# A change to a kernel

A Trainium2 kernel in Tile. Each change is traced through the code before it is run; then its result is given, and at the end why.

## The inputs

From the reference program:

~~~python
kernel_name = 'mk_decoder_postln_d2_seqx_r4_3867a3'
~~~

The reference program's inputs, by name, type and shape:

~~~text
x: float32 [4, 512, 512]
ctx_512: float32 [4, 512, 128]
L0_attn_Wq: float32 [512, 512]
L0_attn_bq: float32 [512]
L0_attn_Wk: float32 [512, 512]
L0_attn_bk: float32 [512]
L0_attn_Wv: float32 [512, 512]
L0_attn_bv: float32 [512]
L0_attn_Wo: float32 [512, 512]
L0_attn_bo: float32 [512]
L0_ffn_w_gate: float32 [2048, 512]
L0_ffn_w_up: float32 [2048, 512]
L0_ffn_w_down: float32 [512, 2048]
L1_attn_Wq: float32 [512, 512]
L1_attn_bq: float32 [512]
L1_attn_Wk: float32 [512, 512]
L1_attn_bk: float32 [512]
L1_attn_Wv: float32 [512, 512]
L1_attn_bv: float32 [512]
L1_attn_Wo: float32 [512, 512]
L1_attn_bo: float32 [512]
L1_xattn_Wq: float32 [128, 128]
L1_xattn_Wk: float32 [128, 128]
L1_xattn_gamma_raw: float32 []
L1_ffn_router_w: float32 [16, 512]
L1_ffn_router_bias: float32 [16]
L1_ffn_Wu: float32 [16, 512, 256]
L1_ffn_Wg: float32 [16, 512, 256]
L1_ffn_Wd: float32 [16, 256, 512]
L1_ffn_Su: float32 [1, 512, 512]
L1_ffn_Sg: float32 [1, 512, 512]
L1_ffn_Sd: float32 [1, 512, 512]
~~~

## The kernel

This version passes the check below. Parts that the changes do not touch are left out, as marked.

~~~python
import math
from contextlib import ExitStack, contextmanager, nullcontext
from itertools import chain, count
import numpy as np
import concourse.bass as bass
import concourse.tile as tile
from concourse import mybir
from concourse.bass import ts
from concourse.masks import make_causal_mask, make_identity
from concourse._compat import with_exitstack
F32 = mybir.dt.float32
BF16 = mybir.dt.bfloat16
# ... lines 13 to 15 left out
AX = mybir.AxisListType
PSUM = bass.MemoryType.PSUM
P = 128
B, S, D = 4, 512, 512
NT = S // P
NK = D // P
NE = 16
# ... lines 23 to 30 left out
SYNC = mybir.DependencyInfo(mybir.DependencyClass.Sync, mybir.DependencyReason.DATA)
@with_exitstack
def decoder_kernel(ctx: ExitStack, tc: tile.TileContext, a: dict, out: bass.AP):
    nc = tc.nc
    V, A, G, T = nc.vector, nc.scalar, nc.gpsimd, nc.tensor
    const = ctx.enter_context(tc.tile_pool(name="const", bufs=1))
    small = ctx.enter_context(tc.tile_pool(name="small", bufs=4))
    ps = {}
    @contextmanager
    def psum(pairs, tps, mms):
        with tc.tile_pool(name="ps_sc", bufs=pairs, space=PSUM) as sc, tc.tile_pool(
            name="ps_tp", bufs=tps, space=PSUM
        ) as tp, tc.tile_pool(name="ps_mm", bufs=mms, space=PSUM) as mm:
            ps.update(sc=sc, tp=tp, mm=mm)
            yield
    def psum_pair():
        return ps["sc"].tile([P, 2, 512], F32, tag="sc", name="sc")
    def psum_tp(dt=F32, n=4):
        return ps["tp"].tile([P, n, P], dt, tag="tp", name="tp")
    def psum_mm():
        return ps["mm"].tile([P, 512], F32, tag="mm", name="mm")
    ident = const.tile([P, P], F32, tag="ident", name="ident")
    make_identity(nc, ident)
    ident16 = const.tile([P, P], BF16, tag="ident16", name="ident16")
    make_identity(nc, ident16)
    mask16 = const.tile([P, P], BF16, tag="mask16", name="mask16")
    make_causal_mask(nc, mask16, NEG)
    eps_t = const.tile([P, 1], F32, tag="eps", name="eps_t")
    G.memset(eps_t, LN_EPS)
    ones = const.tile([P, P], F32, tag="ones", name="ones")
    G.memset(ones, 1.0)
    had = const.tile([P, P], F32, tag="had", name="had")
    nc.sync.dma_start(had, a["hadamard"])
    iota_i = const.tile([P, NE], mybir.dt.int32, tag="iotai", name="iota_i")
    G.iota(iota_i, pattern=[[1, NE]], base=0, channel_multiplier=0)
    iota = const.tile([P, NE], F32, tag="iota", name="iota")
    V.tensor_copy(iota, iota_i)
    thr = const.tile([P, B * NT], F32, tag="thr", name="thr")
    ctx_parts = [tc.dram_tile([P, B * S], BF16, name=f"ctx_part{k}") for k in range(3)]
    keys = [tc.dram_tile([P, 8, B * S], BF16, name=f"keys{k}") for k in range(2)]
    X = []
    for b in range(B):
        xb = const.tile([P, NT, D], F32, tag=f"x{b}", name=f"x{b}")
        X.append(xb)
    def load_x(b):
        nc.sync.dma_start(
            X[b], a["x"][ts(b, S), :].rearrange("(t p) d -> p t d", p=P)
        )
    def layernorm(b, x=None):
        x = X[b] if x is None else x
        st = small.tile([P, NT, 6], F32, tag="bst", name="bst")
        mv = small.tile([P, NT, 2], F32, tag="bmv", name="bmv")
        for i in range(NT):
            V.bn_stats(st[:, i, :], x[:, i, :])
            V.bn_aggr(mv[:, i, :], st[:, i, :])
        sd = small.tile([P, NT], F32, tag="bsd", name="bsd")
        A.activation(sd, mv[:, :, 1], AF.Sqrt, bias=eps_t)
        rs = small.tile([P, NT], F32, tag="brs", name="brs")
        V.reciprocal(rs, sd)
        for i in range(NT):
            V.tensor_scalar(
                x[:, i, :], x[:, i, :], mv[:, i, 0:1], rs[:, i : i + 1],
                ALU.subtract, ALU.mult,
            )
    def transposed(b, dst, scale=None):
        for i in range(NT):
            tp = psum_tp()
            for c in range(NK):
                T.transpose(tp[:, c, :], X[b][:, i, ts(c, P)], ident)
            if i % 2:
                A.activation(dst[:, :, ts(i, P)], tp, AF.Copy, scale=scale or 1.0)
            elif scale is None:
                V.tensor_copy(dst[:, :, ts(i, P)], tp)
            else:
                V.tensor_scalar(dst[:, :, ts(i, P)], tp, scale, None, ALU.mult)
# ... lines 106 to 111 stand in the diff
            w = {}
            bias = {}
            for k in "qkvo":
                if k in "qk":
                    bias[k] = wp.tile([P, NK], F32, tag="b" + k, name=pre + "b" + k)
                    nc.scalar.dma_start(bias[k], a[f"{pre}_attn_b{k}"])
                else:
                    bias[k] = wp.tile([P, D], F32, tag="b" + k, name=pre + "b" + k)
                    nc.scalar.dma_start(
                        bias[k], a[f"{pre}_attn_b{k}"].partition_broadcast(P)
                    )
                w[k] = wp.tile([P, NK, D], F32, tag="w" + k, name=pre + "w" + k)
                nc.scalar.dma_start(
                    w[k], a[f"{pre}_attn_W{k}"].rearrange("(c p) o -> p c o", p=P)
# ... lines 126 to 310 stand in the diff
            def call(*args, **kw):
                ins = op(*args, **kw)
                if last:
                    tc.add_manual_dep(ins.ins, last[0].name, ORDER, reason="in_order")
                last[:] = [ins.ins]
            return call
        return pinned(T.matmul), pinned(T.transpose)
    XD, XG, XP = 16, 8, 8
    KPART = (0, 1, 2, 0, 1, 2, 0, 1)
    def split_context(pool):
        for b in range(B):
            ct = pool.tile([P, S], F32, tag="ct", name="ct")
            nc.sync.dma_start(ct, a["ctxT"][:, ts(b, S)])
            G.tensor_scalar(ct, ct, 0.25, None, ALU.mult)
            for k in range(3):
                c = pool.tile([P, S], BF16, tag=f"ct{k}", name=f"ct{k}")
                G.tensor_copy(c, ct)
                nc.sync.dma_start(ctx_parts[k][:, ts(b, S)], c)
                if k < 2:
                    G.tensor_tensor(ct, ct, c, ALU.subtract)
            yield
        for p, k in enumerate(KPART):
            nc.sync.dma_start(
                keys[0][ts(p, XD)], ctx_parts[k].rearrange("(g d) t -> d g t", d=XD)
            )
        one = pool.tile([P, S], BF16, tag="ct0", name="ct0")
        G.memset(one, 1.0)
        for r in range(P // 32):
            nc.sync.dma_start(
                keys[1][32 * r : 32 * r + XD], ctx_parts[2].rearrange("(g d) t -> d g t", d=XD)
            )
            for b in range(B):
                nc.sync.dma_start(
                    keys[1][32 * r + XD : 32 * (r + 1), :, ts(b, S)],
                    one[:XD].unsqueeze(1).to_broadcast([XD, XG, S]),
                )
        yield
    def cross_attention(background):
        HD, NG, NJ, NP = XD, XG, 4, XP
        multiply, transpose = in_order()
        with tc.tile_pool(name="ck", bufs=1) as kp, tc.tile_pool(
            name="cx", bufs=2
        ) as xp, tc.tile_pool(name="cpt", bufs=3) as pt, tc.tile_pool(
            name="co", bufs=2
        ) as po:
            zero = kp.tile([P, D], F32, tag="zero", name="zero")
            G.memset(zero, 0.0)
            KS, KL, VA, XL = [], [], [], []
            for k in range(2):
                KS.append(kp.tile([P, NG, S], BF16, tag=f"ks{k}", name=f"ks{k}"))
                KL.append(kp.tile([P, NG, S], BF16, tag=f"kl{k}", name=f"kl{k}"))
                t = kp.tile([P, NT, NG, 32], F32, tag=f"va{k}", name=f"va{k}")
                V.memset(t, 1.0)
                VA.append(t)
            for k in range(3):
                t = kp.tile([P, NT, NJ, 32], BF16, tag=f"xl{k}", name=f"xl{k}")
                V.memset(t, 0.0)
                XL.append(t)
            def load(b):
                nc.sync.dma_start(KS[b % 2], keys[0][:, :, ts(b, S)])
                nc.sync.dma_start(KL[b % 2], keys[1][:, :, ts(b, S)])
                cv = xp.tile([P, NT, P], F32, tag="cv", name="cv")
                nc.sync.dma_start(
                    cv, a["ctx"][ts(b, S), :].rearrange("(t p) d -> p t d", p=P)
                )
                G.tensor_copy(
                    VA[b % 2][:, :, :, :HD], cv.rearrange("p t (g e) -> p t g e", e=HD)
                )
            def mine(n):
                b, g = divmod(n, NG)
                return X[b][:, :, g * NJ * HD : (g + 1) * NJ * HD].rearrange(
                    "p i (j e) -> p i j e", e=HD
                )
            XS, QS, QL, NM = {}, {}, {}, {}
            def split(n):
                b, g = divmod(n, NG)
                if g == 0:
                    load(b)
                xs = XS[n] = xp.tile([P, NT, NJ, NP, HD], BF16, tag="xs", name="xs")
                QS[n] = xp.tile([P, NJ, NT, P], BF16, tag="qs", name="qs", bufs=4)
                rest = xp.tile([P, NT, NJ, HD], F32, tag="rest", name="rest")
                src = mine(n)
                for k, (lo, hi) in enumerate(((0, 3), (3, 6), (6, 8))):
                    for p in range(lo, hi):
                        G.tensor_copy(xs[:, :, :, p, :], src if p == lo else xs[:, :, :, lo, :])
                    if k < 2:
                        G.tensor_tensor(rest, src, xs[:, :, :, lo, :], ALU.subtract)
                        src = rest
                G.tensor_copy(XL[n % 3][:, :, :, :HD], xs[:, :, :, NP - 1, :])
            def turn(n, h):
                tp = psum_tp(BF16, 8)
                for k in range(8):
                    j, i = divmod(k, NT)
                    transpose(
                        tp[:, k, :], XS[n][:, i, 2 * h + j].rearrange("p k e -> p (k e)"), ident16
                    )
                A.copy(QS[n][:, 2 * h : 2 * h + 2], tp.rearrange("p (j i) t -> p j i t", i=NT))
            def maxima(n, i, h):
                b, g = divmod(n, NG)
                if i == h == 0:
                    NM[n] = po.tile([P, NT, NJ], F32, tag="nm", name="nm")
                sc = psum_pair()
                for j in range(2):
                    multiply(
                        sc[:, j, :], QS[n][:, 2 * h + j, i, :], KS[b % 2][:, g, :],
                        start=True, stop=True,
                    )
                V.tensor_reduce(
                    NM[n][:, i, 2 * h : 2 * h + 2], sc, AX.X, ALU.max, negate=True
                )
                if i == NT - 1 and h:
                    nm, xl = NM[n], XL[n % 3]
                    V.tensor_copy(xl[:, :, :, HD], nm)
                    V.tensor_tensor(nm, nm, xl[:, :, :, HD], ALU.subtract)
                    V.tensor_copy(xl[:, :, :, HD + 1], nm)
                    V.tensor_tensor(xl[:, :, :, HD + 2], nm, xl[:, :, :, HD + 1], ALU.subtract)
            def least(n):
                tp = psum_tp(BF16)
                for i in range(NT):
                    transpose(
                        tp[:, i, :], XL[n % 3][:, i].rearrange("p j e -> p (j e)"), ident16
                    )
                ql = QL[n] = xp.tile([P, NT * P], BF16, tag="ql", name="ql")
                A.copy(ql, tp.rearrange("p i t -> p (i t)"))
            def softmax(n, kb):
                b, g = divmod(n, NG)
                p = pt.tile([P, NJ, S], F32, tag="p", name="p")
                sc = [psum_pair() for _ in range(NJ // 2)]
                for j in range(NJ):
                    multiply(
                        sc[j // 2][:, j % 2, :], KS[b % 2][:, g, ts(kb, P)],
                        QS[n][:, j].rearrange("p i t -> p (i t)"), start=True, stop=False,
                    )
                for j in range(NJ):
                    rows = slice(32 * j, 32 * (j + 1))
                    multiply(
                        sc[j // 2][:, j % 2, :], KL[b % 2][rows, g, ts(kb, P)], QL[n][rows],
                        start=False, stop=True,
                    )
                for h in range(NJ // 2):
                    A.activation(p[:, 2 * h : 2 * h + 2, :], sc[h], AF.Exp)
                return p
            def values(n, kb, o, p):
                b, g = divmod(n, NG)
                for j in range(NJ):
                    multiply(
                        o[32 * j : 32 * (j + 1), :], VA[b % 2][:, kb, g, :], p[:, j, :],
                        start=(kb == 0), stop=(kb == NT - 1),
                    )
            def finish(n, o):
                b, g = divmod(n, NG)
                oT = po.tile([P, S], F32, tag="oT", name="oT")
                A.copy(oT, o)
                yield
                tp = psum_tp()
                for i in range(NT):
                    transpose(tp[:, i, :], oT[:, ts(i, P)], ident)
                tv = tp.rearrange("p i (j e) -> p i j e", e=32)
                ri = small.tile([P, NT, NJ], F32, tag="ri", name="ri")
                V.reciprocal(ri, tv[:, :, :, HD])
                oc = po.tile([P, NT, NJ, HD], F32, tag="oc", name="oc")
                V.tensor_tensor(
                    oc, tv[:, :, :, :HD],
                    ri.unsqueeze(3).to_broadcast([P, NT, NJ, HD]), ALU.mult,
                )
                G.tensor_tensor(mine(n), oc, mine(n), ALU.add)
                if g == NG - 1:
                    layernorm(b)
            total = B * NG
# ... lines 480 to 484 left out
            for t in range(NT * total + 7):
                (n, i), k, v = divmod(t, NT), t - 5, t - 6
                if n < total:
                    maxima(n, i, 0)
                late, p = p, softmax(*divmod(k, NT)) if 0 <= k < NT * total else None
                if late:
                    if v % NT == 0:
                        o = psum_mm()
                    values(*divmod(v, NT), o, late)
                    if v % NT == NT - 1:
                        end = finish(v // NT, o)
                        next(end)
                if n < total:
                    maxima(n, i, 1)
                if i == 0 and 0 < n <= total:
                    least(n - 1)
                elif i in (1, 2) and n + 1 < total:
                    turn(n + 1, i - 1)
                elif i == 3:
                    next(end, None) if end else None
                    if n + 2 < total:
                        split(n + 2)
                if t > 2 * NT:
                    background()
                if i == 0 and 0 < n <= NS:
                    nc.sync.dma_start(
                        xs[ts(n - 1, LS * P), :].rearrange("(j p) d -> p j d", p=P),
                        zero.unsqueeze(1).to_broadcast([P, LS, D]),
                    )
            next(end, None)
    def ternary(pool, stage, name, rows, cols):
        src = a[name].rearrange("(c p) o -> p c o", p=P)
        nc_, step = rows // P, 1024
        q = pool.tile([P, nc_, cols], BF16, tag=name, name=name + "_q")
        if cols >= step:
            pieces = [(slice(c, c + 1), ts(h, step)) for c in range(nc_) for h in range(cols // step)]
        else:
            k = step // cols
            pieces = [(slice(c, c + k), slice(0, cols)) for c in range(0, nc_, k)]
        def load(p):
            shape = src[:, p[0], p[1]].shape
            w = stage.tile(list(shape), F32, tag="w", name="w")
            nc.sync.dma_start(w, src[:, p[0], p[1]])
            return w
        def steps():
            part = small.tile([P, len(pieces)], F32, tag="wpart", name="wpart")
            for n, p in enumerate(pieces):
                V.tensor_reduce(
                    part[:, n : n + 1], load(p), AX.XY, ALU.add, apply_absolute_value=True
                )
                yield
            tot = small.tile([P, 1], F32, tag="wtot", name="wtot")
            V.tensor_reduce(tot, part, AX.X, ALU.add)
            yield
            ps = psum_tp().rearrange("p n t -> p (n t)")
            T.matmul(ps[:, :1], ones, tot, start=True, stop=True)
            V.tensor_scalar(mean, ps[:, :1], 1.0 / (rows * cols), Q_EPS, ALU.mult, ALU.max)
            inv = small.tile([P, 1], F32, tag="winv", name="winv")
            V.reciprocal(inv, mean)
            for p in pieces:
                w = load(p)
                V.tensor_scalar(w, w, inv, MAGIC, ALU.mult, ALU.add)
                V.tensor_scalar(w, w, MAGIC - 1.0, MAGIC + 1.0, ALU.max, ALU.min)
                A.activation(q[:, p[0], p[1]], w, AF.Copy, bias=-MAGIC)
                yield
        mean = pool.tile([P, 1], F32, tag=name + "m", name=name + "_m")
        return q, mean, steps()
    def ffn0(gate, up, down):
        NC, H = NF // P, NF // 2
        c2 = float(np.float32(1.0 / np.sqrt(NF)))
        with tc.tile_pool(name="fx", bufs=2) as xp, tc.tile_pool(
            name="fh", bufs=3
        ) as hp, tc.tile_pool(name="fy", bufs=3) as yp:
            (wg, mg, _), (wu, mu, _), (wd, md, _) = gate, up, down
            pe, dve, act, pool = ({} for _ in range(4))
# ... lines 560 to 565 left out
            def multiply(*args, **kw):
                then(pe, T.matmul(*args, **kw))
            def transpose(*args):
                then(pe, T.transpose(*args))
            def act_copy(*args):
                then(act, A.copy(*args))
            def act_fn(*args, **kw):
                then(act, A.activation(*args, **kw))
            def g(op, *args):
                then(pool, getattr(G, op)(*args))
            def part(t):
                return X[t // NT][:, t % NT, :]
            state = [{} for _ in range(B * NT)]
            def scales(m, r, c):
                v("tensor_scalar", m, m, c, Q_EPS, ALU.mult, ALU.max)
                v("reciprocal", r, m)
                v("tensor_scalar", r, r, 128.0, c, ALU.mult, ALU.mult)
            def largest(t):
                d = state[t]
                m = small.tile([P, 1], F32, tag="qm", name="qm")
                v("tensor_reduce", m, part(t), AX.X, ALU.max, True)
                d["r"] = small.tile([P, 1], F32, tag="qr", name="qr")
                scales(m, d["r"], 1.0)
                for k, w in (("sg", mg), ("su", mu)):
                    d[k] = small.tile([P, 1], F32, tag=k, name=k)
                    g("tensor_scalar", d[k], m, w, 1.0 / 128.0, ALU.mult, ALU.mult)
            def integers(t):
                d = state[t]
                tq = xp.tile([P, D], F32, tag="t", name="t")
                d["xq"] = xp.tile([P, D], BF16, tag="xq", name="xq")
                v("tensor_scalar", tq, part(t), d["r"], MAGIC, ALU.mult, ALU.add)
                v("tensor_scalar", d["xq"], tq, MAGIC, 127.0, ALU.subtract, ALU.min)
            def turned(t):
                d = state[t]
                tp = psum_tp(BF16)
                for c in range(NK):
                    transpose(tp[:, c, :], d["xq"][:, ts(c, P)], ident16)
                d["xqT"] = xp.tile([P, NK, P], BF16, tag="xqT", name="xqT")
                act_copy(d["xqT"], tp)
            def first(t, f):
# ... lines 606 to 638 left out
            def level(t, n, half, on):
                d = state[t]
                src, dst = (d["y"], d["z"]) if n % 2 == 0 else (d["z"], d["y"])
                src, dst = (
# ... lines 643 to 651 left out
            def largest2(t):
# ... lines 653 to 657 left out
                d["sd"] = small.tile([P, 1], F32, tag="sd", name="sd")
# ... lines 659 to 679 left out
            def residual(t):
                d, x, (b, i) = state[t], part(t), divmod(t, NT)
                v("scalar_tensor_tensor", x, d["pd"], d["sd"], x, ALU.mult, ALU.add)
                if i == 0:
                    d["mv"] = small.tile([P, NT, 2], F32, tag="bmv", name="bmv")
                else:
                    d["mv"] = state[t - 1]["mv"]
                st = small.tile([P, 6], F32, tag="bst1", name="bst1")
                v("bn_stats", st, x)
                v("bn_aggr", d["mv"][:, i, :], st)
                if i == NT - 1:
                    sd = small.tile([P, NT], F32, tag="bsd", name="bsd")
                    act_fn(sd, d["mv"][:, :, 1], AF.Sqrt, bias=eps_t)
                    d["rs"] = sd
            def normalized(t):
                d = state[t]
                rs = small.tile([P, NT], F32, tag="brs", name="brs")
# ... lines 697 to 703 left out
            total = B * NT
            def at(q, behind, work, *args):
# ... lines 706 to 745 left out
        def tile(self, b, i):
            if self.b != b:
                self.b = b
                cT = self.pool.tile([P, S], F32, tag="scT", name="scT")
                nc.sync.dma_start(cT, a["ctxT"][:, ts(b, S)])
                self.qk = []
                for k in range(2):
                    ps = psum_tp().rearrange("p n t -> p (n t)")
                    T.matmul(ps, self.w[k], cT, start=True, stop=True)
                    t = self.pool.tile([P, S], F32, tag=f"sqk{k}", name=f"sqk{k}")
                    V.tensor_copy(t, ps)
                    self.qk.append(t)
            ps = psum_tp().rearrange("p n t -> p (n t)")
            T.matmul(ps, self.qk[0][:, ts(i, P)], self.qk[1], start=True, stop=True)
            s = self.pool.tile([P, S], F32, tag="sim", name="sim")
            A.activation(s, ps, AF.Copy, scale=float(np.float32(1.0 / (math.sqrt(32.0) * 4))))
            return s
# ... lines 763 to 797 left out
    NBP = NS * LS
    def experts(xs, ys):
        with tc.tile_pool(name="mx", bufs=1) as xp:
# ... lines 801 to 816 left out
            G.affine_select(
                lower, ones16, pattern=[[1, P]], compare_op=ALU.is_gt, fill=0.0,
                base=0, channel_multiplier=-1,
# ... lines 820 to 827 left out
            xT = []
            def route(b):
                pr = psum_mm()
# ... lines 831 to 841 left out
                nm = small.tile([P, NT], F32, tag="rm", name="rm")
# ... lines 843 to 874 left out
            def shared(b, acc):
                for half in range(2):
                    h = xp.tile([P, F // P, S], F32, tag="sh", name="sh", bufs=2)
                    for f in range(F // P):
                        col = ts(half * (F // P) + f, P)
                        pp = psum_pair()
# ... lines 881 to 889 left out
                    for k in range(NT // 2):
                        po = psum_pair()
# ... lines 892 to 902 left out
            with tc.tile_pool(name="sims3", bufs=1) as sp, tc.tile_pool(name="adj", bufs=2) as ap:
# ... lines 904 to 909 left out
                rest = sp.tile([P, 1], F32, tag="rest", name="rest")
# ... lines 911 to 941 left out
            first = xp.tile([P, NE], F32, tag="first", name="first")
            V.tensor_tensor(first, end, nb, ALU.subtract)
            V.tensor_scalar(first, first, float(P), None, ALU.mult)
            row = xp.tile([P, TT, NE], F32, tag="row", name="row")
# ... lines 946 to 968 left out
            new = xp.tile([1, NBP], F32, tag="new", name="new")
# ... lines 970 to 985 left out
            with tc.tile_pool(name="mw", bufs=1) as wp, tc.tile_pool(name="mh", bufs=3) as hp:
# ... lines 987 to 989 left out
                for k in range(LS):
                    for s in range(NS):
# ... lines 992 to 1010 left out
                        for e in sent:
                            tc.add_manual_dep(d.ins, e.ins.name, SYNC, reason="all rows are there")
# ... lines 1013 to 1017 left out
                        pp = psum_pair()
# ... lines 1019 to 1058 left out
    def selecting(batches, pool, before=()):
# ... lines 1060 to 1064 left out
    with tc.tile_pool(name="sims", bufs=1) as mp:
        selection, background = selecting((0, 1), mp, split_context(mp))
# ... lines 1067 to 1070 left out
    with tc.tile_pool(name="tern", bufs=1) as qp:
        with tc.tile_pool(name="tst", bufs=2) as sp, psum(3, 1, 1):
# ... lines 1073 to 1084 left out
    with tc.tile_pool(name="sims2", bufs=1) as mp:
        selection, background = selecting((2, 3), mp)
# ... lines 1087 to 1092 left out
def _laid_out(i):
# ... lines 1094 to 1097 left out
    for n in ("L0_attn", "L1_attn"):
        for k in "qkvo":
            m[f"{n}_W{k}"] = c(i[f"{n}_W{k}"].T)
            bias = i[f"{n}_b{k}"]
# ... lines 1102 to 1132 left out
~~~

## The check

Each version is built for the chip and then run in the instruction-level simulator with its race detector on. The run must end, and the outputs must be finite and agree with the reference within bounds. A version can fail by a data race, a semaphore race, a deadlock, NaN or inf, wrong values, a read of memory that it has not written, or a refusal by the build. The simulator fills memory that was never written with NaN and refuses most reads of bytes that still belong to an earlier tile. Tile gives a tile its slot at its first write; tiles of one tag take their slots in the order in which the code first writes them, while other ready work may be reordered; a deadlock over slots is found when the kernel is built.

## Change 1, to the kernel above

~~~diff
--- before.py
+++ after.py
@@ -106,6 +106,7 @@
     def self_attention(pre, first, background=lambda: None):
         HD, NG, NJ = 32, 4, 4
         scale = 1.0 / math.sqrt(HD)
+        multiply, transpose = T.matmul, T.transpose
         with tc.tile_pool(name=pre + "w", bufs=1) as wp, tc.tile_pool(
             name=pre + "qkv", bufs=2
         ) as qp, tc.tile_pool(name=pre + "o", bufs=2) as po:
@@ -126,185 +127,211 @@
                 )
             pick = wp.tile([P, NJ, P], BF16, tag="pick", name="pick")
             G.memset(pick, 0.0)
+            spread = wp.tile([P, P], BF16, tag="spread", name="spread")
+            G.memset(spread, 0.0)
             for r in range(NJ):
                 G.memset(pick[32 * r : 32 * r + 3, r, :], 1.0)
+                G.memset(spread[32 * r : 32 * r + 6, 32 * r : 32 * (r + 1)], 1.0)
+                G.memset(spread[32 * r : 32 * r + 3, 32 * r : 32 * (r + 1)], 0.0)
             PM = []
             VA = []
             for k in range(2):
                 t = wp.tile([P, NT, NJ, 32], BF16, tag=f"pm{k}", name=f"pm{k}")
                 G.memset(t, 0.0)
                 PM.append(t)
-                t = wp.tile([P, NT, 4 * NG, 2 * HD], F32, tag=f"va{k}", name=f"va{k}")
-                G.memset(t, 1.0)
+                t = wp.tile([P, NT, 4 * NG, HD], F32, tag=f"va{k}", name=f"va{k}")
                 VA.append(t)
-            def project(b):
-                xt = wp.tile([P, NK, S], F32, tag="xt", name="xt")
+            XT, Q, K, ST, SUM, NM, O = {}, {}, {}, {}, {}, {}, {}
+            def load(b):
+                XT[b] = qp.tile([P, NK, S], F32, tag="xt", name="xt")
                 if first:
                     nc.sync.dma_start(
-                        xt, a["xT"][:, ts(b, S)].rearrange("(c p) t -> p c t", p=P)
+                        XT[b], a["xT"][:, ts(b, S)].rearrange("(c p) t -> p c t", p=P)
                     )
                     load_x(b)
-                else:
-                    transposed(b, xt)
-                G.tensor_tensor(
-                    X[b], X[b], bias["o"].unsqueeze(1).to_broadcast([P, NT, D]), ALU.add
-                )
-                qT = qp.tile([P, NK, S], F32, tag="qT", name="qT")
-                kT = qp.tile([P, NK, S], F32, tag="kT", name="kT")
-                va = VA[b % 2]
-                for f in range(NK):
-                    pp = psum_pair()
-                    for j, k in enumerate("qk"):
-                        for c in range(NK):
-                            T.matmul(
-                                pp[:, j, :], w[k][:, c, ts(f, P)], xt[:, c, :],
-                                start=(c == 0), stop=(c == NK - 1),
-                            )
-                    V.tensor_scalar(
-                        qT[:, f, :], pp[:, 0, :], bias["q"][:, f : f + 1], scale,
-                        ALU.add, ALU.mult,
-                    )
-                    A.activation(
-                        kT[:, f, :], pp[:, 1, :], AF.Identity, bias=bias["k"][:, f : f + 1]
-                    )
-                    pv = psum_mm()
+            def turned(b, i):
+                if not first:
+                    tp = psum_tp()
                     for c in range(NK):
-                        T.matmul(
-                            pv, xt[:, c, ts(f, P)], w["v"][:, c, :],
+                        transpose(tp[:, c, :], X[b][:, i, ts(c, P)], ident)
+                    A.copy(XT[b][:, :, ts(i, P)], tp)
+                G.tensor_tensor(X[b][:, i, :], X[b][:, i, :], bias["o"], ALU.add)
+            def project(b, f, k):
+                xt = XT[b]
+                if k == "q" and f == 0:
+                    Q[b] = qp.tile([P, NK, S], F32, tag="qT", name="qT")
+                    K[b] = qp.tile([P, NK, S], F32, tag="kT", name="kT")
+                pp = psum_mm()
+                for c in range(NK):
+                    if k == "v":
+                        multiply(
+                            pp, xt[:, c, ts(f, P)], w[k][:, c, :],
                             start=(c == 0), stop=(c == NK - 1),
                         )
+                    else:
+                        multiply(
+                            pp, w[k][:, c, ts(f, P)], xt[:, c, :],
+                            start=(c == 0), stop=(c == NK - 1),
+                        )
+                if k == "q":
+                    V.tensor_scalar(
+                        Q[b][:, f, :], pp, bias["q"][:, f : f + 1], scale, ALU.add, ALU.mult
+                    )
+                elif k == "k":
+                    A.activation(K[b][:, f, :], pp, AF.Identity, bias=bias["k"][:, f : f + 1])
+                else:
                     V.tensor_tensor(
-                        va[:, f, :, :HD], pv.rearrange("p (h e) -> p h e", e=HD),
+                        VA[b % 2][:, f], pp.rearrange("p (h e) -> p h e", e=HD),
                         bias["v"].rearrange("p (h e) -> p h e", e=HD), ALU.add,
                     )
-                    yield qT, kT, va
-            def maxima(g, i, qkv, nm):
-                qT, kT, _ = qkv
-                n = (i + 1) * P
+            def maxima(n, i):
+                b, g = divmod(n, NG)
+                if n not in ST:
+                    ST[n] = po.tile([P, NT, 2, NJ], F32, tag="st", name="st")
+                    SUM[n] = po.tile([P, NT, NJ], F32, tag="sum", name="sum")
+                st = ST[n]
+                m = i + 1
                 sc = [psum_pair() for _ in range(NJ // 2)]
+                at = [sc[r // 2][:, r % 2, : m * P] for r in range(NJ)]
                 for r in range(NJ):
                     rows = slice(HD * r, HD * (r + 1))
-                    T.matmul(
-                        sc[r // 2][:, r % 2, :n], qT[rows, g, ts(i, P)], kT[rows, g, :n],
+                    multiply(
+                        at[r], Q[b][rows, g, ts(i, P)], K[b][rows, g, : m * P],
                         start=True, stop=False,
                     )
                 for r in range(NJ):
-                    T.matmul(
-                        sc[r // 2][:, r % 2, n - P : n], ident16, mask16,
-                        start=False, stop=True,
-                    )
+                    multiply(at[r][:, i * P :], ident16, mask16, start=False, stop=True)
                 for h in range(NJ // 2):
                     V.tensor_reduce(
-                        nm[:, i, 2 * h : 2 * h + 2], sc[h][:, :, :n], AX.X, ALU.max, negate=True
-                    )
-            def parts(g, nm):
-                pm = PM[g % 2]
-                rest = po.tile([P, NT, NJ], F32, tag="rest", name="rest")
-                V.tensor_copy(pm[:, :, :, 0], nm)
-                V.tensor_tensor(rest, nm, pm[:, :, :, 0], ALU.subtract)
-                V.tensor_copy(pm[:, :, :, 1], rest)
-                V.tensor_tensor(pm[:, :, :, 2], rest, pm[:, :, :, 1], ALU.subtract)
+                        st[:, i, 0, 2 * h : 2 * h + 2], sc[h][:, :, : m * P], AX.X, ALU.max,
+                        negate=True,
+                    )
+                for r in range(NJ):
+                    e = po.tile([P, m * P], BF16, tag="e", name="e")
+                    A.activation(
+                        e, at[r], AF.Exp, bias=st[:, i, 0, r : r + 1],
+                        accum_out=SUM[n][:, i, r : r + 1],
+                    )
+            def parts(n):
+                st, pm = ST[n], PM[n % 2]
+                V.reciprocal(st[:, :, 1, :], SUM[n])
+                to = [
+                    pm[:, :, :, k : k + 6].rearrange("p i j (k c) -> p i k j c", c=3)[..., 0]
+                    for k in range(3)
+                ]
+                rest = po.tile([P, NT, 2, NJ], F32, tag="rest", name="rest")
+                V.tensor_copy(to[0], st)
+                V.tensor_tensor(rest, st, to[0], ALU.subtract)
+                V.tensor_copy(to[1], rest)
+                V.tensor_tensor(to[2], rest, to[1], ALU.subtract)
+            def least(n):
                 tp = psum_tp(BF16)
                 for i in range(NT):
-                    T.transpose(tp[:, i, :], pm[:, i].rearrange("p j e -> p (j e)"), ident16)
-                nmT = po.tile([P, S], BF16, tag="nmT", name="nmT")
-                A.copy(nmT, tp.rearrange("p i t -> p (i t)"))
-                return nmT
-            def softmax(g, kb, qkv, nmT):
-                qT, kT, _ = qkv
+                    transpose(
+                        tp[:, i, :], PM[n % 2][:, i].rearrange("p j e -> p (j e)"), ident16
+                    )
+                NM[n] = po.tile([P, S], BF16, tag="nmT", name="nmT")
+                A.copy(NM[n], tp.rearrange("p i t -> p (i t)"))
+            PR = {}
+            def softmax(n, kb):
+                b, g = divmod(n, NG)
                 q = slice(kb * P, S)
-                n = S - kb * P
-                p = po.tile([P, NJ, n], F32, tag=f"p{kb}", name=f"p{kb}", bufs=1)
+                m = S - kb * P
+                p = PR[n, kb] = po.tile(
+                    [P, NJ, m], F32, tag=f"p{kb}", name=f"p{kb}", bufs=2 if kb == 2 else 1
+                )
                 sc = [psum_pair() for _ in range(NJ // 2)]
+                at = [sc[r // 2][:, r % 2, :m] for r in range(NJ)]
                 for r in range(NJ):
                     rows = slice(HD * r, HD * (r + 1))
-                    T.matmul(
-                        sc[r // 2][:, r % 2, :n], kT[rows, g, ts(kb, P)], qT[rows, g, q],
-                        start=True, stop=False,
+                    multiply(
+                        at[r], K[b][rows, g, ts(kb, P)], Q[b][rows, g, q], start=True, stop=False
                     )
                 for r in range(NJ):
-                    T.matmul(
-                        sc[r // 2][:, r % 2, :n], pick[:, r, :], nmT[:, q],
-                        start=False, stop=False,
-                    )
+                    multiply(at[r], pick[:, r, :], NM[n][:, q], start=False, stop=False)
                 for r in range(NJ):
-                    T.matmul(sc[r // 2][:, r % 2, :P], mask16, ident16, start=False, stop=True)
+                    multiply(at[r][:, :P], mask16, ident16, start=False, stop=True)
                 for h in range(NJ // 2):
-                    A.activation(p[:, 2 * h : 2 * h + 2, :], sc[h][:, :, :n], AF.Exp)
-                return p
-            def values(g, o, pr, va, kbs):
-                for kb in kbs:
+                    heads = p[:, 2 * h : 2 * h + 2, :]
+                    A.activation(heads, sc[h][:, :, :m], AF.Exp)
+            def values(n):
+                b, g = divmod(n, NG)
+                o = psum_pair()
+                for kb in range(NT):
                     for j in range(NJ):
-                        cols = slice(64 * (j % 2), 64 * (j % 2 + 1))
-                        T.matmul(
-                            o[cols, j // 2, kb * P :], va[:, kb, NJ * g + j, :], pr[kb][:, j, :],
-                            start=(kb == 0), stop=(kb == NT - 1),
+                        multiply(
+                            o[HD * j : HD * (j + 1), 0, kb * P :], VA[b % 2][:, kb, NJ * g + j, :],
+                            PR[n, kb][:, j, :], start=(kb == 0), stop=(kb == NT - 1),
                         )
-                    background()
-            def finish(g, oT, oc):
-                for h in range(2):
-                    tp = psum_tp()
-                    for i in range(NT):
-                        T.transpose(tp[:, i, :], oT[:, h, ts(i, P)], ident)
-                    tv = tp.rearrange("p i (j e) -> p i j e", e=2 * HD)
-                    ri = small.tile([P, NT, 2], F32, tag="ri", name="ri")
-                    V.reciprocal(ri, tv[:, :, :, HD])
-                    f = (NJ * g + 2 * h) * HD
-                    V.tensor_tensor(
-                        oc[:, :, f : f + 2 * HD].rearrange("p i (j e) -> p i j e", e=HD),
-                        tv[:, :, :, :HD], ri.unsqueeze(3).to_broadcast([P, NT, 2, HD]), ALU.mult,
-                    )
-            def output(b, oc):
+                multiply(o[:, 1, :], spread, NM[n], start=True, stop=True)
+                if g == 0:
+                    O[b] = po.tile([P, NG, S], F32, tag="oT", name="oT")
+                u = po.tile([P, S], F32, tag="u", name="u")
+                A.copy(u, o[:, 0, :])
+                V.tensor_tensor(O[b][:, g, :], u, o[:, 1, :], ALU.mult)
+            def output(b):
+                x = X[b]
+                st = small.tile([P, NT, 6], F32, tag="bst", name="bst")
+                mv = small.tile([P, NT, 2], F32, tag="bmv", name="bmv")
                 for i in range(NT):
-                    tp = psum_tp()
-                    for c in range(NK):
-                        T.transpose(tp[:, c, :], oc[:, i, ts(c, P)], ident)
-                    ocT = po.tile([P, NK, P], F32, tag="ocT", name="ocT")
-                    A.copy(ocT, tp)
                     pw = psum_mm()
                     for c in range(NK):
-                        T.matmul(
-                            pw, ocT[:, c, :], w["o"][:, c, :],
+                        multiply(
+                            pw, O[b][:, c, ts(i, P)], w["o"][:, c, :],
                             start=(c == 0), stop=(c == NK - 1),
                         )
-                    V.tensor_tensor(X[b][:, i, :], pw, X[b][:, i, :], ALU.add)
-                layernorm(b)
+                    V.tensor_tensor(x[:, i, :], pw, x[:, i, :], ALU.add)
+                    V.bn_stats(st[:, i, :], x[:, i, :])
+                    V.bn_aggr(mv[:, i, :], st[:, i, :])
+                    if i < NT - 1:
+                        yield
+                sd = small.tile([P, NT], F32, tag="bsd", name="bsd")
+                A.activation(sd, mv[:, :, 1], AF.Sqrt, bias=eps_t)
+                rs = small.tile([P, NT], F32, tag="brs", name="brs")
+                V.reciprocal(rs, sd)
+                for i in range(NT):
+                    V.tensor_scalar(
+                        x[:, i, :], x[:, i, :], mv[:, i, 0:1], rs[:, i : i + 1],
+                        ALU.subtract, ALU.mult,
+                    )
+                    yield
             total = B * NG
-            for qkv in project(0):
+            load(0)
+            for i in range(NT):
+                turned(0, i)
+            for f in range(NK):
+                for k in "qkv":
+                    project(0, f, k)
+            late = iter(())
+            for t in range(NT * total + 6):
+                n, m = divmod(t, NT)
+                k = t - 5
+                if n < total:
+                    maxima(n, NT - 1 - m)
+                if m == 0 and 0 < n <= total:
+                    least(n - 1)
+                if 0 <= k < NT * total:
+                    softmax(k // NT, (2, 1, 0, 3)[k % NT])
+                if m == 1 and n > 1:
+                    values(n - 2)
+                if m == NT - 1 and n < total:
+                    parts(n)
+                b = (t - 2) // (NT * NG) + 1
+                if b < B and t >= 2:
+                    u = (t - 2) % (NT * NG)
+                    if u == 0:
+                        load(b)
+                    if u < NT:
+                        turned(b, u)
+                b, u = (t - 6) // (NT * NG) + 1, (t - 6) % (NT * NG)
+                if b < B and t >= 6 and u % NT < 3:
+                    project(b, u // NT, "qkv"[u % NT])
+                next(late, None)
+                if m == 1 and n > 1 and (n - 2) % NG == NG - 1:
+                    late = output((n - 2) // NG)
+                background()
+            for _ in late:
                 pass
-            new, old, nmT, oT, oc = qkv, None, None, None, None
-            for n in range(total + 1):
-                b, g = divmod(n, NG)
-                if g == 0 and n < total:
-                    new = qkv
-                    coming = project(b + 1) if b + 1 < B else iter(())
-                pr = []
-                nm = po.tile([P, NT, NJ], F32, tag="nm", name="nm")
-                for i in range(NT):
-                    if n < total:
-                        maxima(g, i, new, nm)
-                    if n:
-                        pr.append(softmax((n - 1) % NG, i, old, nmT))
-                    if i == 1 and oT is not None:
-                        if n % NG == 2:
-                            oc = po.tile([P, NT, D], F32, tag="oc", name="oc", bufs=1)
-                        finish((n - 2) % NG, oT, oc)
-                        if n % NG == 1:
-                            output(n // NG - 1, oc)
-                if n:
-                    o = psum_pair()
-                    values((n - 1) % NG, o, pr, old[2], range(NT // 2))
-                if n < total:
-                    nmT = parts(g, nm)
-                if n:
-                    values((n - 1) % NG, o, pr, old[2], range(NT // 2, NT))
-                    oT = po.tile([P, 2, S], F32, tag="oT", name="oT")
-                    V.tensor_copy(oT[:, 0, :], o[:, 0, :])
-                    A.copy(oT[:, 1, :], o[:, 1, :])
-                old = new
-                qkv = next(coming, qkv)
-            finish(NG - 1, oT, oc)
-            output(B - 1, oc)
     def in_order():
         last = []
         def pinned(op):
~~~

### Trace

1. Hunks in order.
   - Hunk 1 aliases `multiply, transpose` to `T.matmul, T.transpose`.
   - Hunk 2 adds `spread` (128x128 bf16) and shrinks `VA` to `[P, NT, 16, 32]` without its memset.
   - It moves `xt` from `wp` to `qp` (2 slots), and splits `project` into one PSUM bank per (f, k).
   - `maxima` gains an Exp pass with `accum_out` into `SUM`. `parts` now splits both the negated maximum and 1/sum into PM columns 0 to 5.
   - `softmax` gives tag `p2` two slots. `values` writes 32-row outputs plus a broadcast of 1/sum through `spread`.
   - `output` takes `O[b]` directly and becomes a generator. The driver becomes one loop of 70 trips.

2. `spread`: for r=1, rows 32..37 in columns 32..63 become 1, then rows 32..34 become 0, leaving rows 35..37 at 1. Starts are multiples of 32. The second memset overlaps the first, and Tile tracks that write-after-write. As lhsT, output rows 32..63 get the sum of NM rows 35..37.

3. Do the PM columns match? `pm[:, :, :, k : k + 6]` split as `(k c)` with c=3 and index 0 keeps columns k and k+3, shape [P, 4, 2, 4], equal to `st`. Maximum parts land in 0..2 and reciprocal parts in 3..5. `pick` has ones in rows 32r..32r+2, so it adds only the maximum. Columns 6..31 stay zero from `G.memset(t, 0.0)`. For k=2 the slice is 2..7, inside 32. The patterns have three free dims, as in `oc` of `finish`. Whether the AP class takes `...` cannot be read from the printed lines.

4. Is `SUM` complete before `V.reciprocal(st[:, :, 1, :], SUM[n])`? Trips t=4n..4n+3 run i=3,2,1,0, and each writes four columns, so 16 of 16. `parts(n)` comes at m=3 after `maxima`. `st[:, :, 0, :]` is filled by the two reduces of each trip. Every element of `st` has a writer before `tensor_copy(to[0], st)`.

5. Does the bf16 tile `e` spoil the sum? The Trainium skill, on ScalarE activation tables, states that the accumulator output adds the fp32 results along the free dim; `SUM` is F32. So only the discarded `e` is rounded, and it has no reader. The bias `st[:, i, 0, r : r + 1]` is a [P,1] operand written by the preceding reduce. Tile places that wait and also keeps ScalarE off the bank until VectorE's read is done.

6. Scores in `maxima`: for i=3, m=4, each head has a 512-column bank. The mask matmul hits `at[r][:, 384:]`; for i=0 it hits 0..127. Row tiles r=0 and r=1 use different banks of a pair, r=2 and r=3 the second pair, so two row tiles never share a bank. `start=True` is the first matmul of each bank.

7. NM lifetime: `least(n)` at t=4n+4, softmax at 4n+5..4n+8, `values(n)` at 4n+9. `NM[n+2]` is written at 4n+12, so two slots suffice. `least` precedes the first softmax: for n=0, t=4 then t=5. PM[n%2] is rewritten at 4n+11, after its transpose.

8. Could the p tags deadlock? The order is kb 2,1,0,3 at 4n+5..4n+8. At t=4n+9 `softmax(n+1, 2)` stands before `values(n)`, so two p2 tiles are live; `bufs=2 if kb == 2 else 1` covers that. p1 of n+1 comes at 4n+10, after `values(n)`; p0 and p3 come later. No cycle.

9. `values`: for kb=0, `o[32j:32j+32, 0, 0:]` starts all 512 columns of quadrant j. kb=1,2,3 then add from columns 128, 256, 384. The has_written behaviour the Trainium skill gives for PSUM is per quadrant and column, so four groups in separate quadrants of one bank do not clear one another. The `spread` product goes to bank 1. `V.tensor_tensor(O[b][:, g, :], u, o[:, 1, :])` has one PSUM input; `u` is in SBUF.

10. Layout of `O`: partition 32j+e, chunk g is feature 128g+32j+e, just the row order of `w["o"]`'s `(c p)`. With `ts(i, P)` as lhsT, the product is tokens by D. The removed transposes and `oc` are not needed. Normalising by the row sum moves to the query columns, which `o[:, 1, :]` also has.

11. Projection timing for b≥1: `load(b)` at t=16(b-1)+2, `turned` at +2..+5, first `project` at +6. All of XT[b] exists when q, f=0 reads `xt[:, c, :]`. Chunk f=0 ends at +8. Group 0 maxima come at 16b, group 1 (f=1 by +11) at 16b+4. Chunk f=3's q and k are at 16b+2 and 16b+3, needed at 16b+12. The last v is at 16b+4, needed by `values(4b)` at 16b+9.

12. Does batch b+2 overwrite live VA or Q? `values(4b+3)` is at 16b+21, and batch b+2's projection begins at 16b+22. Q[b]'s last reader is softmax at 16b+20. The missing VA memset matters only if a byte is unwritten: four v projections write `VA[b % 2][:, f]` fully, and no ones column is read now. XT[b+1] at 16b+2 takes the slot of XT[b-1], finished at 16b-12.

13. End of loop: t=68 runs softmax k=63; t=69 is n=17, m=1, so `values(15)` and `output(3)` follow. `for _ in late` drains it. An earlier `output(b)` begins at 16b+22 and needs eight `next` calls, done by 16b+29, before replacement at 16b+37. It reads the bias-added X[b]; its `bmv` and `bst` hold one tile each of four slots.

14. `background()` runs 70 times; the old code called it 2 per `values`, twice over 16 groups, 64. Its body is left out.

15. Space: `xt` +8 KiB, VA -16, `e` +2, extra p2 +4, `oT` +8, `u` +4, `oc` -8, `ocT` -4, small items under 1. Net about -2 KiB. PSUM needs two pairs at once, as before. The project tile is one bank of 512 fp32.

16. Weighing: no printed line leads to a fault. The riskiest new access is p2 reused across `softmax(n+1, 2)` and `values(n)`, closed by `bufs=2 if kb == 2 else 1`. Remaining doubt lies in the builder's acceptance of `[..., 0]` and `accum_out`, and in the unseen background lines. The forecast is a pass.

Verdict before the run: it passes the check (chance of passing: 84 in 100).

### Result

The version passed the check. It also gave the right result on a Trainium2 chip.

## Why change 1 passed

A near version failed with a data race:

~~~text
PsumBankConflict: PSUM bank conflict (core 0): PE WRITE(sc_393) and the earlier PE WRITE(sc_393) both use PSUM bank 4, partitions 0-31, and nothing orders them: the earlier instruction is PE instruction #64 and engine PE is only synchronized with PE instructions through #46. PSUM collision: two Tensor Engine matmuls from different row tiles (stationary operands at SBUF partitions 0 and 32, tiling mode 32x128) write the same PSUM bank quadrant (partitions 0-127 and 0-127) without ordering. The PE array runs different row tiles of one tiling mode concurrently; on trn2 this is NRT error 1004 (PSUM_COLLISION) at 4 or more fp32 columns per matmul and silently wrong sums at 1-2 columns.
[cut]
~~~

From that version to this one (the hunks that bear on the fault; 2 others are left out):

~~~diff
--- before.py
+++ after.py
@@ -196,50 +192,24 @@
                 st = ST[n]
                 m = i + 1
-                if i > 1:
-                    sc = [psum_pair() for _ in range(NJ // 2)]
-                    at = [sc[r // 2][:, r % 2, : m * P] for r in range(NJ)]
-                elif i == 1:
-                    sc = psum_pair().rearrange("p b (s j e) -> p b s j e", s=2, e=P)
-                    at = [sc[:, r // 2, :, r % 2, :] for r in range(NJ)]
-                    for h in range(2):
-                        multiply(
-                            sc[:, h].rearrange("p s j e -> p (s j e)"), ident16, mask2,
-                            start=True, stop=False,
-                        )
-                else:
-                    sc = psum_pair()[:, 0, :].rearrange("p (j e) -> p j e", e=P)
-                    at = [sc[:, r, :] for r in range(NJ)]
-                    multiply(
-                        sc, ident16, mask16.unsqueeze(1).to_broadcast([P, NJ, P]),
-                        start=True, stop=False,
-                    )
+                sc = [psum_pair() for _ in range(NJ // 2)]
+                at = [sc[r // 2][:, r % 2, : m * P] for r in range(NJ)]
                 for r in range(NJ):
                     rows = slice(HD * r, HD * (r + 1))
-                    keys_ = K[b][rows, g, : m * P]
-                    if i == 1:
-                        keys_ = keys_.rearrange("d (s e) -> d s e", e=P)
                     multiply(
-                        at[r], Q[b][rows, g, ts(i, P)], keys_, start=(i > 1), stop=(i < 2)
-                    )
-                if i > 1:
-                    for r in range(NJ):
-                        multiply(at[r][:, i * P :], ident16, mask16, start=False, stop=True)
-                    for h in range(NJ // 2):
-                        V.tensor_reduce(
-                            st[:, i, 0, 2 * h : 2 * h + 2], sc[h][:, :, : m * P], AX.X, ALU.max,
-                            negate=True,
-                        )
-                elif i == 1:
+                        at[r], Q[b][rows, g, ts(i, P)], K[b][rows, g, : m * P],
+                        start=True, stop=False,
+                    )
+                for r in range(NJ):
+                    multiply(at[r][:, i * P :], ident16, mask16, start=False, stop=True)
+                for h in range(NJ // 2):
                     V.tensor_reduce(
-                        st[:, i, 0, :].rearrange("p (b j) -> p b j", j=2),
-                        sc.rearrange("p b s j e -> p b j s e"), AX.XY, ALU.max, negate=True,
-                    )
-                else:
-                    V.tensor_reduce(st[:, i, 0, :], sc, AX.X, ALU.max, negate=True)
+                        st[:, i, 0, 2 * h : 2 * h + 2], sc[h][:, :, : m * P], AX.X, ALU.max,
+                        negate=True,
+                    )
                 for r in range(NJ):
                     e = po.tile([P, m * P], BF16, tag="e", name="e")
                     A.activation(
-                        e if i != 1 else e.rearrange("p (s e) -> p s e", e=P), at[r], AF.Exp,
-                        bias=st[:, i, 0, r : r + 1], accum_out=SUM[n][:, i, r : r + 1],
+                        e, at[r], AF.Exp, bias=st[:, i, 0, r : r + 1],
+                        accum_out=SUM[n][:, i, r : r + 1],
                     )
             def parts(n):
@@ -268,35 +238,21 @@
                 q = slice(kb * P, S)
                 m = S - kb * P
-                p = PR[kb] = po.tile([P, NJ, m], F32, tag=f"p{kb}", name=f"p{kb}", bufs=1)
-                per = 512 // m if m < 384 else 1
-                banks = NJ // per
-                sc = [psum_pair() for _ in range(-(-banks // 2))]
-                at = [
-                    sc[(r // per) // 2][:, (r // per) % 2, (r % per) * m : (r % per + 1) * m]
-                    for r in range(NJ)
-                ]
-                for r in range(NJ):
-                    multiply(
-                        at[r], pick[:, r, :], NM[n][:, q], start=(r % per == 0), stop=False
-                    )
+                p = PR[n, kb] = po.tile(
+                    [P, NJ, m], F32, tag=f"p{kb}", name=f"p{kb}", bufs=2 if kb == 2 else 1
+                )
+                sc = [psum_pair() for _ in range(NJ // 2)]
+                at = [sc[r // 2][:, r % 2, :m] for r in range(NJ)]
                 for r in range(NJ):
                     rows = slice(HD * r, HD * (r + 1))
                     multiply(
-                        at[r], K[b][rows, g, ts(kb, P)], Q[b][rows, g, q], start=False, stop=True
-                    )
-                for h, pair in enumerate(sc):
-                    each = NJ // len(sc)
-                    heads = p[:, each * h : each * (h + 1), :]
-                    if per == 1:
-                        A.activation(heads, pair[:, :, :m], AF.Exp)
-                    else:
-                        src = pair[:, : banks, :]
-                        A.activation(
-                            heads.rearrange("p (b j) e -> p b (j e)", j=per), src, AF.Exp
-                        )
-                    G.affine_select(
-                        heads[:, :, :P], heads[:, :, :P], pattern=[[0, each], [1, P]],
-                        compare_op=ALU.is_ge, fill=0.0, base=0, channel_multiplier=-1,
-                    )
+                        at[r], K[b][rows, g, ts(kb, P)], Q[b][rows, g, q], start=True, stop=False
+                    )
+                for r in range(NJ):
+                    multiply(at[r], pick[:, r, :], NM[n][:, q], start=False, stop=False)
+                for r in range(NJ):
+                    multiply(at[r][:, :P], mask16, ident16, start=False, stop=True)
+                for h in range(NJ // 2):
+                    heads = p[:, 2 * h : 2 * h + 2, :]
+                    A.activation(heads, sc[h][:, :, :m], AF.Exp)
             def values(n):
                 b, g = divmod(n, NG)
~~~

The easiest place to break was head packing in PSUM. Heads r sit at stationary partitions 32r, hence in different row tiles, and the score matmuls are issued with no wait between them. The PSUM skill page says two TensorE writes from different row tiles must not meet in one bank and quadrant. The message states the same rule.

In `maxima` and `softmax`, `at = [sc[r // 2][:, r % 2, ...` gives each of the four heads its own bank: two pairs, two banks each.

The near version shared banks. In `maxima`, `i == 1` put two heads in a bank (`sc[:, r // 2, :, r % 2, :]`), and its `else` branch put all four in one (`sc[:, r, :]`). In `softmax`, `per = 512 // m if m < 384 else 1` packed two heads at m=256 and four at m=128. Its run reports stationary operands at partitions 0 and 32 in mode 32x128 both writing bank 4 of `sc_393`. That fits heads 0 and 1. The message does not name the site; a packed trip of `maxima` is likely, since it runs before the first `softmax`. The full-height mask and pick matmuls that share a head's bank are not row tiles of that mode, and the passing run accepts them.

The trace in hindsight. Step 6 decided it: heads in separate banks, so "two row tiles never share a bank". It traced this for `maxima` only; `softmax` has the same `at` mapping and was never checked for it. Step 16 named the p2 slot reuse as riskiest, while the near run broke on row tiles in a bank. Recounted and agreeing: 70 trips, 64 old `background()` calls, `values(n)` and `softmax(n+1, 2)` both at 4n+9, eight `next` calls ending at 16b+29, and net -2 KiB. Step 14 rested on left-out lines; the doubts in steps 3 and 16 about `[..., 0]` and `accum_out` are settled by the pass.

To carry over. When K=32 matmuls of several heads start at different stationary partitions, compute each output's bank for every trip and every function that issues them. Packing short score blocks of different row tiles of one tiling mode into one bank quadrant without ordering collides even where their columns are disjoint.
